# Start-up of the binary-layer prologue: input load, ScalarE warm-up and VectorE setup order

A Trainium2 kernel in raw Bass, reviewed for correctness before it was run.

## The reference

~~~python
import numpy as np
import jax
import jax.numpy as jnp
def _softmax(x, axis=-1):
    return jax.nn.softmax(x, axis=axis)
def _gelu(x):
    return jax.nn.gelu(x, approximate=True)
def _silu(x):
    return jax.nn.silu(x)
def _sigmoid(x):
    return jax.nn.sigmoid(x)
def _layernorm(x, axis=-1, eps=1e-05):
    m = jnp.mean(x, axis=axis, keepdims=True)
    v = jnp.var(x, axis=axis, keepdims=True)
    return (x - m) / jnp.sqrt(v + eps)
def _scatter_add(tgt, idx, src, axis=0):
    return tgt.at[idx].add(src)
def _segment_sum(src, seg, n):
    return jax.ops.segment_sum(src, seg, n)
kernel_name = 'mk_adj_resnorm_d4_adj_r2_ca4e2f'
def setup_inputs(seed: int=0):
    np.random.seed(seed)
    _w = jnp.asarray
    def _rec_inputs():
        import jax
        import jax.numpy as jnp
        _gk = jax.random.key(seed)
        x = -0.0002928 + 1 * jax.random.normal(jax.random.fold_in(_gk, 1), (1354, 256), jnp.float32)
        _w = (1.0 + jnp.arange(1354, dtype=jnp.float32)) ** (-0.5)
        _w = _w / _w.mean()
        _pij = jnp.clip(0.0118168 * _w[:, None] * _w[None, :], 0.0, 1.0)
        _a = jax.random.uniform(jax.random.fold_in(_gk, 2), (1354, 1354)) < _pij
        _a = jnp.logical_or(_a, jnp.eye(1354, dtype=bool))
        _af = _a.astype(jnp.float32)
        _af = _af * jax.random.uniform(jax.random.fold_in(_gk, 3), (1354, 1354), jnp.float32, 0.05, 1)
        adj = _af
        return (x, adj)
    x, adj = _rec_inputs()
    def _L0_gnn_setup():
        import jax, jax.numpy as jnp
        import numpy as np
        def _bin_sign(v):
            return jnp.sign(v)
        def _bin_sign_z(v):
            return jnp.maximum(jnp.sign(v), 0.0)
        key = jax.random.key(seed)
        k1, k2, k3 = jax.random.split(key, 3)
        N, D_IN, D_OUT = (4096, 256, 256)
        x = jax.random.normal(k1, (N, D_IN), dtype=jnp.float32)
        support = jax.random.uniform(k2, (N, N), dtype=jnp.float32)
        weight = jax.random.normal(k3, (D_OUT, D_IN), dtype=jnp.float32)
        return {'x': x, 'support': support, 'weight': weight}
    _L0_gnn_all = _L0_gnn_setup()
    _L0_gnn_in = {k: v for k, v in _L0_gnn_all.items() if k in ('weight',)}
    del _L0_gnn_all
    def _L1_gnn_setup():
        import jax, jax.numpy as jnp
        import numpy as np
        N = 3072
        D_IN = 256
        D_OUT = 256
        DENSITY = 0.005
        key = jax.random.key(seed)
        ks = jax.random.split(key, 12)
        x = jax.random.normal(ks[0], (N, D_IN), dtype=jnp.float32)
        adj_a = (jax.random.uniform(ks[1], (N, N)) < DENSITY).astype(jnp.float32)
        adj_b = (jax.random.uniform(ks[2], (N, N)) < DENSITY).astype(jnp.float32)
        W_sa = jax.random.normal(ks[3], (D_IN, D_OUT), dtype=jnp.float32) * (1.414 / np.sqrt(D_IN + D_OUT))
        a_sa = jax.random.normal(ks[4], (1, 2 * D_OUT), dtype=jnp.float32) * (1.414 / np.sqrt(1 + 2 * D_OUT))
        stdv = 1.0 / np.sqrt(D_OUT)
        W_gcnb = jax.random.uniform(ks[5], (D_IN, D_OUT), minval=-stdv, maxval=stdv, dtype=jnp.float32)
        b_gcnb = jax.random.uniform(ks[6], (D_OUT,), minval=-stdv, maxval=stdv, dtype=jnp.float32)
        s = 1.0 / np.sqrt(2 * D_IN)
        Wa = jax.random.uniform(ks[7], (1, 2 * D_IN), minval=-s, maxval=s, dtype=jnp.float32)
        ba = jax.random.uniform(ks[8], (1,), minval=-s, maxval=s, dtype=jnp.float32)
        Wb = jax.random.uniform(ks[9], (1, 2 * D_IN), minval=-s, maxval=s, dtype=jnp.float32)
        bb = jax.random.uniform(ks[10], (1,), minval=-s, maxval=s, dtype=jnp.float32)
        return {'x': x, 'adj_a': adj_a, 'adj_b': adj_b, 'W_sa': W_sa, 'a_sa': a_sa, 'W_gcnb': W_gcnb, 'b_gcnb': b_gcnb, 'Wa': Wa, 'ba': ba, 'Wb': Wb, 'bb': bb}
    _L1_gnn_all = _L1_gnn_setup()
    _L1_gnn_in = {k: v for k, v in _L1_gnn_all.items() if k in ('W_sa', 'a_sa', 'W_gcnb', 'b_gcnb', 'Wa', 'ba', 'Wb', 'bb')}
    del _L1_gnn_all
    def _L2_gnn_setup():
        import jax, jax.numpy as jnp
        import numpy as np
        N = 4096
        F_IN = 256
        F_OUT = 256
        DENSITY = 0.01
        key = jax.random.key(seed)
        k_x, k_adj, k_w, k_b = jax.random.split(key, 4)
        input_features = jax.random.normal(k_x, (N, F_IN), dtype=jnp.float32)
        adj = (jax.random.uniform(k_adj, (N, N)) < DENSITY).astype(jnp.float32)
        idx = jnp.arange(N)
        adj = adj.at[idx, idx].set(1.0)
        W = jax.random.normal(k_w, (F_IN, F_OUT), dtype=jnp.float32) / np.sqrt(F_IN)
        b = jax.random.normal(k_b, (F_OUT,), dtype=jnp.float32) * 0.01
        return {'input_features': input_features, 'adj': adj, 'W': W, 'b': b}
    _L2_gnn_all = _L2_gnn_setup()
    _L2_gnn_in = {k: v for k, v in _L2_gnn_all.items() if k in ('W', 'b')}
    del _L2_gnn_all
    def _L3_gnn_setup():
        import jax, jax.numpy as jnp
        import numpy as np
        N = 4096
        D = 256
        L = 2
        NEG_SLOPE = 0.01
        def _gat_layer(x, W, adj):
            proj = x @ W
            Wh, Ws = jnp.split(proj, 2, axis=-1)
            scores = Wh @ Ws.T
            a = jax.nn.softmax(scores, axis=-1) * adj
            out = a @ Wh
            out = out + x
            return jax.nn.leaky_relu(out, NEG_SLOPE)
        key = jax.random.key(seed)
        k1, k2, k3 = jax.random.split(key, 3)
        inputs = jax.random.normal(k1, (N, D), dtype=jnp.float32)
        adj = jax.random.randint(k2, (N, N), 0, 2).astype(jnp.float32)
        W_stack = jax.random.normal(k3, (L, D, 2 * D), dtype=jnp.float32) * (1.0 / np.sqrt(D))
        return {'inputs': inputs, 'adj': adj, 'W_stack': W_stack}
    _L3_gnn_all = _L3_gnn_setup()
    _L3_gnn_in = {k: v for k, v in _L3_gnn_all.items() if k in ('W_stack',)}
    del _L3_gnn_all
    return {'x': x, 'adj': adj, 'L0_gnn_weight': _L0_gnn_in['weight'], 'L1_gnn_W_sa': _L1_gnn_in['W_sa'], 'L1_gnn_a_sa': _L1_gnn_in['a_sa'], 'L1_gnn_W_gcnb': _L1_gnn_in['W_gcnb'], 'L1_gnn_b_gcnb': _L1_gnn_in['b_gcnb'], 'L1_gnn_Wa': _L1_gnn_in['Wa'], 'L1_gnn_ba': _L1_gnn_in['ba'], 'L1_gnn_Wb': _L1_gnn_in['Wb'], 'L1_gnn_bb': _L1_gnn_in['bb'], 'L2_gnn_W': _L2_gnn_in['W'], 'L2_gnn_b': _L2_gnn_in['b'], 'L3_gnn_W_stack': _L3_gnn_in['W_stack']}
def reference(x, adj, L0_gnn_weight, L1_gnn_W_sa, L1_gnn_a_sa, L1_gnn_W_gcnb, L1_gnn_b_gcnb, L1_gnn_Wa, L1_gnn_ba, L1_gnn_Wb, L1_gnn_bb, L2_gnn_W, L2_gnn_b, L3_gnn_W_stack):
    import jax
    import jax.numpy as jnp
    def _L0_gnn_ref(x, support, weight):
        import jax, jax.numpy as jnp
        import numpy as np
        def _bin_sign(v):
            return jnp.sign(v)
        def _bin_sign_z(v):
            return jnp.maximum(jnp.sign(v), 0.0)
        bw = _bin_sign(weight)
        ba = _bin_sign_z(x)
        xw = ba @ bw.T
        out = support @ xw
        return jax.nn.relu(out)
    def _L1_gnn_ref(x, adj_a, adj_b, W_sa, a_sa, W_gcnb, b_gcnb, Wa, ba, Wb, bb):
        import jax, jax.numpy as jnp
        import numpy as np
        N = 3072
        D_IN = 256
        D_OUT = 256
        DENSITY = 0.005
        type_sum_a = adj_a @ x
        type_sum_b = adj_b @ x
        attn_a = jax.nn.sigmoid(jnp.concatenate([type_sum_a, x], axis=1) @ Wa.T + ba)
        attn_b = jax.nn.sigmoid(jnp.concatenate([type_sum_b, x], axis=1) @ Wb.T + bb)
        h = x @ W_sa
        Hd = h.shape[1]
        s_left = h @ a_sa[0, :Hd]
        s_right = h @ a_sa[0, Hd:]
        scores = s_left[:, None] + s_right[None, :]
        e = jnp.where(adj_a != 0, jnp.exp(-jax.nn.leaky_relu(scores, 0.01)), 0.0)
        attn = e / (jnp.sum(e, axis=1, keepdims=True) + 1e-05)
        x_a = attn @ h
        x_b = adj_b @ (x @ W_gcnb) + b_gcnb
        return jax.nn.sigmoid(attn_a * x_a + attn_b * x_b)
    def _L2_gnn_ref(input_features, adj, W, b):
        import jax, jax.numpy as jnp
        import numpy as np
        N = 4096
        F_IN = 256
        F_OUT = 256
        DENSITY = 0.01
        A = (adj != 0).astype(input_features.dtype)
        hidden = input_features @ W + b
        deg = jnp.sum(A, axis=0)
        return A @ hidden / deg[:, None]
    def _L3_gnn_ref(inputs, adj, W_stack):
        import jax, jax.numpy as jnp
        import numpy as np
        N = 4096
        D = 256
        L = 2
        NEG_SLOPE = 0.01
        def _gat_layer(x, W, adj):
            proj = x @ W
            Wh, Ws = jnp.split(proj, 2, axis=-1)
            scores = Wh @ Ws.T
            a = jax.nn.softmax(scores, axis=-1) * adj
            out = a @ Wh
            out = out + x
            return jax.nn.leaky_relu(out, NEG_SLOPE)
        x = inputs
        for l in range(W_stack.shape[0]):
            x = _gat_layer(x, W_stack[l], adj)
        return x
    x = _layernorm(x + _L0_gnn_ref(x, adj, L0_gnn_weight), axis=-1)
    x = _layernorm(x + _L1_gnn_ref(x, adj, adj, L1_gnn_W_sa, L1_gnn_a_sa, L1_gnn_W_gcnb, L1_gnn_b_gcnb, L1_gnn_Wa, L1_gnn_ba, L1_gnn_Wb, L1_gnn_bb), axis=-1)
    x = _layernorm(x + _L2_gnn_ref(x, adj, L2_gnn_W, L2_gnn_b), axis=-1)
    x = _layernorm(x + _L3_gnn_ref(x, adj, L3_gnn_W_stack), axis=-1)
    return x
_drawn_inputs = setup_inputs
def setup_inputs(seed=0):
    import zlib
    import numpy as np
    out = dict(_drawn_inputs(seed))
    spreads = {}
    factors = {'L1_gnn_a_sa': 8.0, 'L1_gnn_b_gcnb': 8.0, 'L2_gnn_b': 8.0, 'L3_gnn_W_stack': 2.689}
    for name, (base, spread) in spreads.items():
        noise = np.random.default_rng([zlib.crc32(name.encode()), seed]).standard_normal(out[name].shape)
        drawn = base * np.exp(spread * noise) if base else spread * noise
        out[name] = jnp.asarray(drawn.astype(out[name].dtype))
    for name, factor in factors.items():
        out[name] = (out[name] * factor).astype(out[name].dtype)
    return out
~~~

## The kernel before

This version passed the check below.

Parts that the change does not touch are left out, as marked.

~~~python
from contextlib import ExitStack
import concourse.bass as bass
from concourse import mybir
F32 = mybir.dt.float32
BF16 = mybir.dt.bfloat16
ALU = mybir.AluOpType
ACT = mybir.ActivationFunctionType
AX = mybir.AxisListType
P = 128
BANK = 512
LN_EPS = 1e-5
ATTN_EPS = 1e-5
SLOPE = 0.01
MASKED = -3.0e38
class Count:
    def __init__(self, sem, credit=0):
        self.sem, self.credit = sem, credit
    def done(self, n):
        return n + self.credit
    def room(self, i):
        return i + 1
class Chain:
    def __init__(self, eng, sem, steps, i, taken=0):
        self.eng, self.sem, self.base, self.steps, self.n = eng, sem, i * steps, steps, taken
    def link(self, ins):
# ... lines 26 to 28 left out
        self.eng.wait_ge(self.sem, self.base + self.n)
def pipeline(eng, tiles, stages, apart=0, tail=None, left=(), extra=()):
    end = tiles - apart
    deep = max(lag for _, lag in stages)
# ... lines 33 to 39 left out
    with eng.Fori(0, (end - first) // 2) as turn:
        for d in range(2):
            step(turn * 2 + (first + d), (first + d) % 2, first, end - 1)
    if tail is None:
        for s in range(end, tiles + deep):
            step(s, s % 2, s, s)
# ... lines 46 to 55 left out
def gnn_stack(nc, x, adj, w0, w_sa, a_sa, w_gcn, b_gcn, wa, ba, wb, bb, w2, b2, w3, out):
    N, D = x.shape
    T = -(-N // P)
    FULL = N // P
    TAIL = N - FULL * P
    NP = T * P
    KD = D // P
    assert D == 2 * P and T - FULL == 1 and w3.shape[0] == 2
    CH = [(c, min(c + BANK, N)) for c in range(0, N, BANK)]
    EB = BANK // P
    def kk(k):
        return P if k < FULL else TAIL
    ctx = ExitStack()
    with ctx:
        ctx.enter_context(nc.allow_non_contiguous_dma(reason="weight vectors as columns"))
        def sb(name, shape, dt=F32):
            return ctx.enter_context(nc.sbuf_tensor(name, shape, dt))
        def sem(name, credit=0):
            s = Count(ctx.enter_context(nc.semaphore(name)), credit)
# ... lines 75 to 77 left out
        adjT = sb("adjT", [P, T, NP])
        x_all = sb("x_all", [P, T, D])
        feats = sb("feats", [P, T, 2, D + 2])
        xs = sb("xs", [P, 2, D])
# ... lines 82 to 88 left out
        Wcol = sb("Wcol", [P, KD, 6])
        nwl = sb("nwl", [P, KD])
        WLb = sb("WLb", [P, KD, P])
        W2 = sb("W2", [P, KD, D])
        W3 = sb("W3", [P, 2, KD, 2 * D])
        b1b = sb("b1b", [P, D])
        b2b = sb("b2b", [P, D])
        babb = sb("babb", [P, 2])
        hbab = sb("hbab", [P, 2])
        hattn = sb("hattn", [P, T, 2])
        nsr = sb("nsr", [P, T, 1])
        nsl = sb("nsl", [P, NP])
        deg = sb("deg", [P, T])
        pad_deg = sb("pad_deg", [P, T])
        nhalf = sb("nhalf", [P, 1])
        stats = sb("stats", [P, 2, 6])
        mv = sb("mv", [P, 2, 2])
        veps = sb("veps", [P, 2, 1])
        rstd = sb("rstd", [P, 2, 1])
        att_in = sb("att_in", [P, 2, 2])
        att_t = sb("att_t", [P, 2, 2])
        att = sb("att", [P, 2, 2])
        den = sb("den", [P, 2, 1])
        rden = sb("rden", [P, 2, 1])
        idle = sb("idle", [P, 1])
        idle_act = sb("idle_act", [P, 1])
        idle_pool = sb("idle_pool", [P, 1])
        negmax = sb("negmax", [P, 2, 1])
        esum = sb("esum", [P, 2, 1])
        SLOT = T * D * 4
        arena = sb("arena", [P, 7 * T * D])
        base = nc.sbuf_base - 7 * SLOT
        def at(name, slot, shape, dt=F32, skip=0):
            return nc.alloc_sbuf_tensor_at(name, shape, dt, offset=base + slot * SLOT + skip)
        adj_rows = at("adj_rows", 0, [P, 2, NP])
        HALF = SLOT // 2
        rest = at("rest", 1, [P, T, P])
        hi = at("hi", 2, [P, 2, T, P], BF16)
        mid = at("mid", 2, [P, 2, T, P], BF16, HALF)
        lo = at("lo", 3, [P, 2, T, P], BF16)
        xw = at("xw", 3, [P, T, D], BF16, HALF)
        adjTs = at("adjTs", 0, [P, 2, T, P])
        escore = at("escore", 1, [P, 2, T, P])
        eT = at("eT", 3, [P, 2, T, P])
        hid = at("hid", 4, [P, T, 3, D], BF16)
        maskT = at("maskT", 2, [P, 2, T, P], BF16)
        signs = at("signs", 2, [P, 2, N], BF16, HALF)
        probs = at("probs", 2, [P, 2, NP])
        probsT = at("probsT", 3, [P, 2, T, P])
        xT = [at("xT0", 0, [P, KD, NP]), at("xT1", 1, [P, KD, NP])]
        W3T = at("W3T", 6, [P, 2, KD, D])
        x1 = at("x1", 6, [P, T, D])
        w0n = at("w0n", 4, [P, KD, D])
        KB = 2 * KD * D
        w0s = at("w0s", 6, [P, KD, D], BF16)
        w0neg = at("w0neg", 6, [P, KD, D], BF16, 2 * KB)
        w0T = at("w0T", 6, [P, KD, D], BF16, KB)
        pos = at("pos", 5, [P, T, D], BF16)
        posT = at("posT", 5, [P, KD, NP], BF16, HALF)
        a_b = at("a_b", 6, [P, 2 * D], F32, 4 * KB)
        dots = at("dots", 6, [P, D], F32, 8 * KB)
        hidden = at("hidden", 6, [P, 2, D], F32, 4 * KB)
        h_rest = at("h_rest", 6, [P, 2, D], F32, 6 * KB)
        psum = ctx.enter_context(nc.psum_tensor("psum", [P, 8, BANK], F32))
        Wh = [feats[:, :, 0, 0:D], feats[:, :, 1, 0:D]]
        def bank(b, lo_=0, hi_=BANK):
            return psum[:, b, lo_:hi_]
        def bankb(b):
            return psum[:, b, :].bitcast(BF16)
        adj_in_tail = sem("adj_in_tail")
        adj_in = [sem("adj_in_even"), sem("adj_in_odd")]
        x_first_in = sem("x_first_in")
        x_in, w0_in, w_in, a_in, col_in = sem("x_in"), sem("w0_in"), sem("w_in"), sem("a_in"), sem("col_in")
        late_in = sem("late_in")
        pads_zero = sem("pads_zero")
        out_done = [sem("out_done_even", 16), sem("out_done_odd", 16)]
        dve_setup, consts_ready = sem("dve_setup"), sem("consts_ready")
        ident_ready, w0_signed, w0T_ps, w0T_ready = sem("ident_ready"), sem("w0_signed"), sem("w0T_ps"), sem("w0T_ready")
        cols_ready = sem("cols_ready")
        pos_ready, pos_ps, posT_ready, xw_ps, xw_ready = (
            sem("pos_ready"), sem("pos_ps"), sem("posT_ready"), sem("xw_ps"), sem("xw_ready"))
        class Phase:
            def __init__(s, n):
                s.agg_done = sem(n + "_agg_done", 2)
                s.acc_read = sem(n + "_acc_read", 2)
                s.fin_chain = sem(n + "_fin_chain")
                s.var_ready = sem(n + "_var_ready")
                s.rstd_ready = sem(n + "_rstd_ready")
                s.xs_ready = sem(n + "_xs_ready")
                s.x_stored = sem(n + "_x_stored", 2)
                s.xs_turned = sem(n + "_xs_turned", 2)
                s.xT_ready = sem(n + "_xT_ready", 1)
                s.proj_done = sem(n + "_proj_done", 2)
                s.proj_ready = sem(n + "_proj_ready", 1)
        A, B, C, D1, D2 = (Phase(n) for n in ("binary", "attn", "mean", "gat1", "gat2"))
        BANKS_T = -(-T // EB)
# ... lines 185 to 205 left out
                s.last_bank = sem(n + "_last_bank")
        G = [Gat("g1"), Gat("g2")]
        block = ctx.enter_context(nc.Block())
        def credits(eng, *cs):
            for c in cs:
                eng.sem_inc(c.sem, c.credit)
        def parts(engine, c, i, p):
            whole, rest_h = hidden[:, p:p + 1, :], h_rest[:, p:p + 1, :]
            c.link(engine.tensor_copy(hid[:, bass.ds(i, 1), 0, :], whole))
            carry(engine)
            c.link(engine.tensor_tensor(rest_h, whole, hid[:, bass.ds(i, 1), 0, :], ALU.subtract))
            c.link(engine.tensor_copy(hid[:, bass.ds(i, 1), 1, :], rest_h))
            carry(engine)
            return engine.tensor_tensor(hid[:, bass.ds(i, 1), 2, :], rest_h, hid[:, bass.ds(i, 1), 1, :], ALU.subtract)
        def carry(engine):
            if engine is nc.gpsimd:
                nc.gpsimd.tensor_tensor(idle_pool[:, :], nhalf[:, :], nhalf[:, :], ALU.add)
        @block.sync
        def _(sp):
            def load_rows(i, p):
                sp.wait_ge(adjT_turned.sem, (i + 1) * BANKS_T)
                sp.dma_start(adj_rows[:, p, 0:N], adj[i * P:(i + 1) * P, :] if isinstance(i, int) else
                             adj[bass.ds(i * P, P), :]).then_inc(adj_in[p].sem, 16)
            load_rows(0, 0)
            sp.dma_start(x_all[:, 0:EB, :], x[0:EB * P, :].rearrange("(t p) d -> p t d", p=P)).then_inc(x_first_in.sem, 16)
            sp.dma_start(x_all[:, EB:FULL, :], x[EB * P:FULL * P, :].rearrange("(t p) d -> p t d", p=P)).then_inc(x_in.sem, 16)
            sp.wait_ge(pads_zero.sem, 1)
            sp.dma_start(x_all[0:64, FULL, :], x[FULL * P:FULL * P + 64, :]).then_inc(x_in.sem, 16)
            sp.dma_start(x_all[64:TAIL, FULL, :], x[FULL * P + 64:N, :]).then_inc(x_in.sem, 16)
            load_rows(1, 1)
            with sp.Fori(0, FULL // 2 - 1) as pair:
                load_rows(pair * 2 + 2, 0)
                load_rows(pair * 2 + 3, 1)
            sp.wait_ge(adjT_turned.sem, (FULL + 1) * BANKS_T)
            sp.dma_start(adj_rows[0:64, 0, 0:N], adj[FULL * P:FULL * P + 64, :]).then_inc(adj_in_tail.sem, 16)
            sp.dma_start(adj_rows[64:TAIL, 0, 0:N], adj[FULL * P + 64:N, :]).then_inc(adj_in_tail.sem, 16)
            def store(i, p):
                sp.wait_ge(D2.xs_ready.sem, D2.xs_ready.done(i + 1))
                sp.dma_start(out[bass.ds(i * P, P), :], xs[:, p, :]).then_inc(out_done[p].sem, 16)
            with sp.Fori(0, FULL // 2) as pair:
                store(pair * 2, 0)
                store(pair * 2 + 1, 1)
            sp.wait_ge(D2.xs_ready.sem, D2.xs_ready.done(T))
            sp.dma_start(out[FULL * P:N, :], xs[0:TAIL, 0, :]).then_inc(out_done[0].sem, 16)
            sp.wait_ge(out_done[0].sem, 16 * (T + 1) // 2 + out_done[0].credit)
            sp.wait_ge(out_done[1].sem, 16 * (T // 2) + out_done[1].credit)
        @block.gpsimd
        def _(pool):
            credits(pool, hid_split, A.x_stored, B.x_stored, C.x_stored, D1.x_stored)
            nc.gpsimd.memset(ident[:, :], 0.0).then_inc(pool_chain.sem, 1)
            nc.gpsimd.memset(identb[:, :], 0.0).then_inc(pool_chain.sem, 1)
            nc.gpsimd.memset(nhalf[:, :], -0.5).then_inc(consts_ready.sem, 1)
            pool.wait_ge(pool_chain.sem, 2)
            for m in (ident, identb):
# ... lines 260 to 262 left out
            for n, w in enumerate((wa, wb)):
                for half in range(2):
                    for k in range(KD):
                        c = (half * KD + k) * P
                        pool.dma_start(Wcol[:, k, 2 * half + n:2 * half + n + 1],
                                       w[:, c:c + P].rearrange("a p -> p a")).then_inc(col_in.sem, 16)
            pool.dma_start(babb[:, 0:1], ba.partition_broadcast(P)).then_inc(col_in.sem, 16)
# ... lines 270 to 273 left out
            for l in range(2):
                pool.dma_start(W3[:, l, :, :], w3[l].rearrange("(k p) n -> p k n", p=P)).then_inc(late_in.sem, 16)
            pool.wait_ge(consts_ready.sem, 1)
            def rsqrt(ph):
                def stage(i, p):
                    pool.wait_ge(ph.var_ready.sem, ph.var_ready.done(i + 1))
                    nc.gpsimd.tensor_tensor(rstd[:, p, :], veps[:, p, :], nhalf[:, :], ALU.pow).then_inc(ph.rstd_ready.sem, 1)
                return stage
            def store_x(ph, dst):
                def stage(i, p):
                    pool.wait_ge(ph.xs_ready.sem, ph.xs_ready.done(i + 1))
                    nc.gpsimd.tensor_copy(dst[:, bass.ds(i, 1), :], xs[:, p:p + 1, :]).then_inc(ph.x_stored.sem, 1)
                return stage
            pipeline(pool, T, [(rsqrt(A), 2), (store_x(A, x_all), 2)])
            def split_hidden(i, p):
                if isinstance(i, int) and i == T - 1:
                    return
                pool.wait_ge(B.proj_ready.sem, B.proj_ready.done(i + 1))
                parts(nc.gpsimd, Chain(pool, hid_chain.sem, 3, i), i, p).then_inc(hid_split.sem, 1)
            pipeline(pool, T, [(rsqrt(B), 2), (store_x(B, x_all), 2), (split_hidden, 3)])
            pipeline(pool, T, [(rsqrt(C), 2), (store_x(C, x_all), 2)])
            pipeline(pool, T, [(store_x(D1, x1), 0)])
            pipeline(pool, T, [(rsqrt(D2), 0)])
        @block.scalar
        def _(act):
# ... lines 299 to 302 left out
            act.dma_start(W1[:, :, D:2 * D], w_sa.rearrange("(k p) n -> p k n", p=P)).then_inc(w_in.sem, 16)
            def xT_evac(ph, b, whole=None):
                def stage(i, p):
                    act.wait_ge(ph.xs_turned.sem, ph.xs_turned.done(i + 1))
                    if whole is not None:
                        nc.scalar.activation(whole[:, :, bass.ds(i * P, P)], bank(b, 0, D).rearrange("p (k n) -> p k n", k=KD),
                                             ACT.Copy)
                    act.wait_ge(ph.proj_done.sem, ph.proj_done.room(i))
                    nc.scalar.activation(xTs[:, p, :, :], bank(b, 0, D).rearrange("p (k n) -> p k n", k=KD),
                                         ACT.Copy).then_inc(ph.xT_ready.sem, 1)
                return stage
            def adj_evac(i, p):
                act.wait_ge(A.agg_done.sem, A.agg_done.room(i))
                for g in range(BANKS_T):
                    k0, k1 = g * EB, min(g * EB + EB, T)
                    act.wait_ge(adjT_turned.sem, adjT_turned.done(i * BANKS_T + g + 1))
                    src = bank(g, 0, (k1 - k0) * P).rearrange("p (k n) -> p k n", n=P)
                    nc.scalar.activation(adjT[:, k0:k1, bass.ds(i * P, P)], src, ACT.Copy)
                    last = nc.scalar.activation(hi[:, p, k0:k1, :], src, ACT.Copy)
                    last.then_inc(adjT_banks_read.sem, 1)
            def middle_bits(i, p):
                act.wait_ge(rest_ready.sem, i + 1)
                act.wait_ge(A.agg_done.sem, A.agg_done.room(i))
                nc.scalar.activation(mid[:, p, :, :], rest[:, :, :], ACT.Copy).then_inc(mid_ready.sem, 1)
            act.wait_ge(consts_ready.sem, 1)
            nc.scalar.activation(idle_act[:, :], nhalf[:, :], ACT.Copy)
            adj_evac(0, 0)
            act.wait_ge(w0T_ps.sem, 1)
            nc.scalar.activation(w0T[:, :, :], bankb(7)[:, 0:KD * D].rearrange("p (k n) -> p k n", k=KD),
                                 ACT.Copy).then_inc(w0T_ready.sem, 1)
            middle_bits(0, 0)
            for g in range(BANKS_T):
                t0, t1 = g * EB, min(g * EB + EB, T)
                act.wait_ge(pos_ps.sem, g + 1)
                nc.scalar.activation(posT[:, :, t0 * P:t1 * P],
                                     bankb(5 + g).rearrange("p (k n) -> p k n", k=KD)[:, :, 0:(t1 - t0) * P],
                                     ACT.Copy).then_inc(posT_ready.sem, 1)
            def copy_adj(i, p):
                if isinstance(i, int) and i == 0:
                    act.wait_ge(adjT_turned.sem, adjT_turned.done(BANKS_T * T))
                act.wait_ge(aggz_done.sem, aggz_done.room(i))
                nc.scalar.activation(adjTs[:, p, :, :], adjT[:, :, bass.ds(i * P, P)], ACT.Copy).then_inc(bprep_adj.sem, 1)
            xT_a = xT_evac(A, 5)
            pipeline(act, T, [(xT_a, 3), (after_first(adj_evac), 0), (after_first(middle_bits), 0)],
                     tail=[(xT_a, T - 3), (xT_a, T - 2), (copy_adj, 0), (xT_a, T - 1)], extra=[(copy_adj, 0)])
            def exp_scores(i, p):
                act.wait_ge(bprep_score.sem, i + 1)
                act.wait_ge(B.agg_done.sem, B.agg_done.room(i))
                nc.scalar.activation(eT[:, p, :, :], escore[:, p, :, :], ACT.Exp).then_inc(bprep_exp.sem, 1)
            def gates(i, p):
# ... lines 353 to 356 left out
            def w3T_evac(l, _):
                if l == 1:
                    act.wait_ge(m3_ps.sem, 1)
                for half, b in ((0, 6), (1, 4)):
                    act.wait_ge(w3_turned.sem, 2 * l + half + 1)
                    nc.scalar.activation(W3T[:, half, :, :], bank(b).rearrange("p (k n) -> p k n", k=KD),
                                         ACT.Copy).then_inc(w3T_ready.sem, 1)
            def m3_evac(l, _):
                act.wait_ge(m3_ps.sem, l + 1)
                nc.scalar.activation(M3[:, l, :, :], bank(1).rearrange("p (k n) -> p k n", k=KD),
                                     ACT.Copy).then_inc(m3_ready.sem, 1)
            xT_b = xT_evac(B, 5)
            pipeline(act, T, [(after_first(copy_adj), 0), (gates, 2), (xT_b, 3), (exp_scores, 0)],
# ... lines 370 to 372 left out
            def proj_evac(ph, wh):
                def stage(i, p):
                    act.wait_ge(ph.proj_done.sem, ph.proj_done.done(i + 1))
                    nc.scalar.activation(wh[:, bass.ds(i, 1), :], bank(7, 0, D).unsqueeze(1), ACT.Copy).then_inc(ph.proj_ready.sem, 1)
                return stage
            class q_evac:
                def __init__(self, g):
                    self.g = g
                def evac(self, i, p, b):
                    act.wait_ge(self.g.q_done.sem, i + 1)
                    act.wait_ge(self.g.scores_done.sem, self.g.scores_done.room(i))
                    nc.scalar.activation(Qs[:, p, :, :], bank(b, 0, D).rearrange("p (m n) -> p m n", m=KD),
                                         ACT.Copy).then_inc(self.g.Qs_ready.sem, 1)
                def start(self, i, p):
                    self.evac(0, 0, 2)
# ... lines 388 to 413 left out
        def _(dve):
            credits(dve, A.acc_read, B.acc_read, C.acc_read, D1.acc_read, D2.acc_read,
                    A.proj_ready, B.proj_ready, G[0].max_ready, G[1].max_ready, G[0].probsT_ready, G[1].probsT_ready)
            for o in out_done:
                dve.sem_inc(o.sem, o.credit)
            nc.vector.memset(x_all[:, FULL, :], 0.0).then_inc(dve_setup.sem, 1)
            dve.wait_ge(dve_setup.sem, 1)
            nc.vector.memset(adj_rows[:, :, N:NP], 0.0).then_inc(pads_zero.sem, 1)
            nc.vector.memset(feats[:, :, 1, D:D + 2], 1.0)
            nc.vector.memset(WLb[:, :, :], 0.0).then_inc(dve_setup.sem, 1)
            nc.vector.memset(pad_deg[:, :], 0.0).then_inc(dve_setup.sem, 1)
            dve.wait_ge(dve_setup.sem, 3)
            nc.vector.memset(pad_deg[:, FULL:T], 1.0).then_inc(dve_setup.sem, 1)
            dve.wait_ge(dve_setup.sem, 4)
            nc.vector.memset(pad_deg[0:TAIL, FULL:T], 0.0).then_inc(dve_setup.sem, 1)
            dve.wait_ge(w0_in.sem, 16)
            nc.vector.tensor_scalar(w0neg[:, :, :], w0n[:, :, :], 0.0, None, ALU.is_lt).then_inc(dve_setup.sem, 1)
            dve.wait_ge(dve_setup.sem, 6)
            nc.vector.scalar_tensor_tensor(out=w0s[:, :, :], in0=w0n[:, :, :], scalar=0.0, in1=w0neg[:, :, :],
                                           op0=ALU.is_gt, op1=ALU.subtract).then_inc(w0_signed.sem, 1)
            def rest_bits(i, p):
                if isinstance(i, int) and i == 0:
                    pass
                else:
                    dve.wait_ge(lo_ready.sem, i)
                for g in range(BANKS_T):
                    k0, k1 = g * EB, min(g * EB + EB, T)
                    dve.wait_ge(adjT_banks_read.sem, adjT_banks_read.done(BANKS_T * i + g + 1))
                    last = nc.vector.tensor_tensor(rest[:, k0:k1, :], adjT[:, k0:k1, bass.ds(i * P, P)], hi[:, p, k0:k1, :],
                                                   ALU.subtract)
                last.then_inc(rest_ready.sem, 1)
            def lower_bits(i, p):
                dve.wait_ge(mid_ready.sem, i + 1)
                nc.vector.tensor_tensor(lo[:, p, :, :], rest[:, :, :], mid[:, p, :, :], ALU.subtract).then_inc(lo_ready.sem, 1)
            dve.wait_ge(x_first_in.sem, 16)
            nc.vector.tensor_scalar(pos[:, 0:EB, :], x_all[:, 0:EB, :], 0.0, None, ALU.is_gt).then_inc(pos_ready.sem, 1)
            rest_bits(0, 0)
            dve.wait_ge(x_in.sem, 48)
            for t0 in range(EB, T, EB):
                t1 = min(t0 + EB, T)
                nc.vector.tensor_scalar(pos[:, t0:t1, :], x_all[:, t0:t1, :], 0.0, None, ALU.is_gt).then_inc(pos_ready.sem, 1)
            lower_bits(0, 0)
            for t0 in range(0, T, 2):
                t1 = min(t0 + 2, T)
                dve.wait_ge(xw_ps.sem, t0 // 2 + 1)
                nc.vector.tensor_copy(xw[:, t0:t1, :], bank(t0 // 2, 0, (t1 - t0) * D).rearrange("p (t n) -> p t n", n=D))\
                    .then_inc(xw_ready.sem, 1)
            dve.wait_ge(a_in.sem, 16)
            dve.wait_ge(w_in.sem, 16 * 2)
            for half, dst in ((0, nwl), (1, None)):
                for k in range(KD):
                    acc = nwl[:, k:k + 1] if half == 0 else Wcol[:, k, 4:5]
                    nc.vector.tensor_tensor_reduce(out=dots[:, :], in0=W1[:, k, D:2 * D],
                                                   in1=a_b[:, half * D:(half + 1) * D], scale=-1.0, scalar=0.0,
                                                   op0=ALU.mult, op1=ALU.add, accum_out=acc).then_inc(dve_setup.sem, 1)
                    dve.wait_ge(dve_setup.sem, 7 + half * KD + k)
            for k in range(KD):
                nc.vector.tensor_scalar(WLb[:, k, :], WLb[:, k, :], nwl[:, k:k + 1], None, ALU.add)
            dve.wait_ge(col_in.sem, 16 * 10)
            nc.vector.tensor_scalar(hbab[:, :], babb[:, :], 0.5, None, ALU.mult).then_inc(cols_ready.sem, 1)
            dve.wait_ge(cols_ready.sem, 1)
            def norm_stats(ph, i, p, c):
                c.link(nc.vector.bn_stats(stats[:, p, :], vbuf[:, p, :]))
                nc.vector.memset(idle[:, :], 0.0)
                c.link(nc.vector.bn_aggr(mv[:, p, :], stats[:, p, :]))
                nc.vector.tensor_scalar(veps[:, p, :], mv[:, p, 1:2], LN_EPS, None, ALU.add).then_inc(ph.var_ready.sem, 1)
            def norm_apply(ph, free):
                def stage(i, p):
                    free(i, p)
                    dve.wait_ge(ph.rstd_ready.sem, i + 1)
                    nc.vector.tensor_scalar(xs[:, p, :], vbuf[:, p, :], mv[:, p, 0:1], rstd[:, p, :], ALU.subtract,
                                            ALU.mult).then_inc(ph.xs_ready.sem, 1)
                return stage
            def xs_free(ph):
                def free(i, p):
                    dve.wait_ge(ph.xs_turned.sem, ph.xs_turned.room(i))
                    dve.wait_ge(ph.x_stored.sem, ph.x_stored.room(i))
                return free
            def finish_a(i, p):
                c = Chain(dve, A.fin_chain.sem, 3, i)
                dve.wait_ge(A.agg_done.sem, A.agg_done.done(i + 1))
                ins = nc.vector.scalar_tensor_tensor(out=vbuf[:, p:p + 1, :], in0=bank(3 + p, 0, D).unsqueeze(1), scalar=0.0,
                                                     in1=x_all[:, bass.ds(i, 1), :], op0=ALU.max, op1=ALU.add)
                c.link(ins)
                norm_stats(A, i, p, c)
# ... lines 499 to 516 left out
            EARLY = T - 4
# ... lines 518 to 528 left out
            def scores_b(i, p):
                dve.wait_ge(score_chain.sem, i * 2 + 1)
                if isinstance(i, int) and i == 0:
                    dve.wait_ge(A.proj_ready.sem, A.proj_ready.done(FULL))
                    add_scores(i, p, range(EARLY, FULL))
                    evac_a(T - 1, (T - 1) % 2)
                    dve.wait_ge(A.proj_ready.sem, A.proj_ready.done(T))
                    last = add_scores(i, p, [FULL])
                else:
                    last = add_scores(i, p, range(T))
                Chain(dve, score_chain.sem, 2, i, 1).link(last)
                nc.vector.scalar_tensor_tensor(out=escore[:, p, :, :], in0=escore[:, p, :, :], scalar=SLOPE,
                                               in1=escore[:, p, :, :], op0=ALU.mult, op1=ALU.min).then_inc(bprep_score.sem, 1)
            def finish_b(i, p):
                c = Chain(dve, B.fin_chain.sem, 10, i)
# ... lines 544 to 547 left out
                dve.wait_ge(B.agg_done.sem, B.agg_done.done(i + 1))
                c.link(nc.vector.tensor_scalar(den[:, p, :], bank(2 + p, D, D + 1), ATTN_EPS, None, ALU.add))
                c.link(nc.vector.reciprocal(rden[:, p, :], den[:, p, :]))
                dve.wait_ge(att_ready.sem, i + 1)
                c.link(nc.vector.tensor_scalar(att[:, p, :], att_t[:, p, :], 0.5, 0.5, ALU.mult, ALU.add))
                c.link(nc.vector.tensor_scalar(vbuf[:, p, :], vbuf[:, p, :], att[:, p, 1:2], None, ALU.mult))
                c.link(nc.vector.tensor_tensor(rden[:, p, :], rden[:, p, :], att[:, p, 0:1], ALU.mult))
                nc.vector.scalar_tensor_tensor(out=vbuf[:, p, :], in0=bank(2 + p, 0, D), scalar=rden[:, p, :], in1=vbuf[:, p, :],
                                               op0=ALU.mult, op1=ALU.add).then_inc(gate_in_ready.sem, 1)
            def finish_b2(i, p):
                c = Chain(dve, B.fin_chain.sem, 10, i, 6)
                dve.wait_ge(gate_ready.sem, i + 1)
                c.link(nc.vector.tensor_scalar(vbuf[:, p, :], vbuf[:, p, :], 0.5, 0.5, ALU.mult, ALU.add))
                c.link(nc.vector.tensor_tensor(vbuf[:, p:p + 1, :], vbuf[:, p:p + 1, :], x_all[:, bass.ds(i, 1), :], ALU.add))
                norm_stats(B, i, p, c)
            def evac_b(i, p):
# ... lines 564 to 569 left out
            def mask_tile(i, p):
                nc.vector.tensor_scalar(maskT[:, p, :, :], adjT[:, :, bass.ds(i * P, P)], 0.0, None,
                                        ALU.not_equal).then_inc(mask_ready.sem, 1)
            def mask(i, p):
# ... lines 574 to 583 left out
            def finish_c(i, p):
# ... lines 585 to 590 left out
                c.link(nc.vector.scalar_tensor_tensor(out=vbuf[:, p:p + 1, :], in0=bank(3 + p, 0, D).unsqueeze(1), scalar=r,
                                                      in1=x_all[:, bass.ds(i, 1), :], op0=ALU.mult, op1=ALU.add))
                norm_stats(C, i, p, c)
            apply_c = norm_apply(C, xs_free(C))
            pipeline(dve, T, [(finish_c, 2), (mask, 0), (apply_c, 2)])
            nc.vector.memset(probs[:, :, N:NP], 0.0).then_inc(pads_zero.sem, 1)
            def turn_evac(g):
                def stage(i, p):
                    dve.wait_ge(g.turned.sem, g.turned.done(i + 1))
                    if isinstance(i, int) and i == T - 1:
                        for b in range(BANKS_T):
                            k0, k1 = b * EB, min(b * EB + EB, T)
                            nc.vector.tensor_tensor(probsT[:, p, k0:k1, :], bank(3 + b, 0, (k1 - k0) * P).rearrange("p (k n) -> p k n", n=P),
                                                    adjT[:, k0:k1, bass.ds(i * P, P)], ALU.mult).then_inc(g.last_bank.sem, 1)
# ... lines 605 to 620 left out
            def out_d1(i, p):
                gat_out(D1, Chain(dve, D1.fin_chain.sem, 1, i), i, p, x_all)
            def finish_d1(i, p):
                dve.wait_ge(D1.acc_read.sem, D1.acc_read.done(i + 1))
# ... lines 625 to 635 left out
            def finish_d2(i, p):
                c = Chain(dve, D2.fin_chain.sem, 5, i, 1)
                dve.wait_ge(D2.acc_read.sem, D2.acc_read.done(i + 1))
                c.link(nc.vector.scalar_tensor_tensor(out=vbuf[:, p, :], in0=vbuf[:, p, :], scalar=SLOPE, in1=vbuf[:, p, :],
                                                      op0=ALU.mult, op1=ALU.max))
                c.link(nc.vector.tensor_tensor(vbuf[:, p:p + 1, :], vbuf[:, p:p + 1, :], x_all[:, bass.ds(i, 1), :], ALU.add))
                norm_stats(D2, i, p, c)
            apply_d = norm_apply(D2, out_free)
# ... lines 644 to 648 left out
        def _(pe):
# ... lines 650 to 655 left out
            def adj_turn(i, p):
                if isinstance(i, int) and i == FULL:
                    pe.wait_ge(adj_in_tail.sem, 32)
                else:
                    pe.wait_ge(adj_in[p].sem, (i - p) * 8 + 16)
                for g in range(BANKS_T):
                    pe.wait_ge(adjT_banks_read.sem, i * BANKS_T + g + 1)
                    for k in range(g * EB, min(g * EB + EB, T)):
                        last = nc.tensor.transpose(bank(g, (k % EB) * P, (k % EB) * P + P), adj_rows[:, p, k * P:(k + 1) * P],
                                                   ident[:, :])
                    last.then_inc(adjT_turned.sem, 1)
# ... lines 667 to 675 left out
            for g in range(BANKS_T):
                t0, t1 = g * EB, min(g * EB + EB, T)
                pe.wait_ge(pos_ready.sem, g + 1)
                for t in range(t0, t1):
                    for k in range(KD):
                        c = k * EB * P + (t - t0) * P
                        last = nc.tensor.transpose(bankb(5 + g)[:, c:c + P], pos[:, t, k * P:(k + 1) * P], identb[:, :])
                last.then_inc(pos_ps.sem, 1)
            pe.wait_ge(adjT_banks_read.sem, adjT_banks_read.done(BANKS_T))
            for t in range(T):
                if t % EB == 0:
                    pe.wait_ge(posT_ready.sem, t // EB + 1)
                for k in range(KD):
                    last = nc.tensor.matmul(bank(t // 2, (t % 2) * D, (t % 2 + 1) * D), posT[:, k, t * P:(t + 1) * P], w0T[:, k, :],
                                            start=(k == 0), stop=(k == KD - 1))
                if t % 2 or t == T - 1:
                    last.then_inc(xw_ps.sem, 1)
            pe.wait_ge(xw_ready.sem, BANKS_T)
            def turn_x(ph, b, bank_free=None):
                def stage(i, p):
                    pe.wait_ge(ph.xs_ready.sem, i + 1)
                    if bank_free is None:
                        pe.wait_ge(ph.xT_ready.sem, ph.xT_ready.room(i))
                    else:
# ... lines 700 to 704 left out
            def agg_a(i, p):
                pe.wait_ge(lo_ready.sem, i + 1)
                if isinstance(i, int) and i == 0:
                    pe.wait_ge(xw_ready.sem, -(-T // 2))
                if not (isinstance(i, int) and i < 2):
                    pe.wait_ge(A.xs_ready.sem, i - 1)
                for k in range(T):
                    for part in (hi, mid, lo):
                        last = nc.tensor.matmul(bank(3 + p, 0, D), part[0:kk(k), p, k, :], xw[0:kk(k), k, :],
                                                start=(k == 0 and part is hi), stop=(k == T - 1 and part is lo))
                last.then_inc(A.agg_done.sem, 1)
# ... lines 716 to 728 left out
            def agg_z(i, p):
                if isinstance(i, int) and i == 0:
                    pe.wait_ge(A.proj_ready.sem, A.proj_ready.done(FULL))
                pe.wait_ge(bprep_adj.sem, i + 1)
                if not (isinstance(i, int) and i < 2):
                    pe.wait_ge(gate_in_ready.sem, i - 1)
                for k in range(T):
                    if k == FULL and isinstance(i, int) and i == 0:
                        pe.wait_ge(A.proj_ready.sem, A.proj_ready.done(T))
                    last = nc.tensor.matmul(bank(p, 0, D + 2), adjTs[0:kk(k), p, k, :], feats[0:kk(k), k, 0, :],
# ... lines 739 to 746 left out
            def proj_b(i, p):
# ... lines 748 to 751 left out
                last.then_inc(B.proj_done.sem, 1)
            def agg_c(i, p, ks=None):
                first_tile = isinstance(i, int) and i == 0
                pe.wait_ge(mask_ready.sem, i + 1)
# ... lines 756 to 771 left out
            def turn_w3(l, _):
# ... lines 773 to 775 left out
                for half, b in ((0, 6), (1, 4)):
                    if l == 1:
                        pe.wait_ge(w3T_ready.sem, half + 1)
                    for e in range(KD):
                        for k in range(KD):
# ... lines 781 to 807 left out
            class scores:
# ... lines 809 to 835 left out
                def start(self, b, _):
                    if b == 0:
                        pe.wait_ge(self.g.Qs_ready.sem, 1)
                    pe.wait_ge(self.ph.xT_ready.sem, self.ph.xT_ready.done(min(-(-CH[b][1] // P), T)))
                    last = self.chunk(b, 0, 0)
                    if b == len(CH) - 1:
# ... lines 842 to 866 left out
            def agg_d(ph, g, wh):
                def stage(i, p):
# ... lines 869 to 872 left out
                    for k in range(T):
                        if last_tile and k % EB == 0:
                            pe.wait_ge(g.last_bank.sem, k // EB + 1)
                        last = nc.tensor.matmul(bank(6, 0, D), probsT[0:kk(k), p, k, :], wh[0:kk(k), k, :],
                                                start=(k == 0), stop=(k == T - 1))
# ... lines 878 to 892 left out
_INS = ['x', 'adj', 'L0_gnn_weight', 'L1_gnn_W_sa', 'L1_gnn_a_sa', 'L1_gnn_W_gcnb', 'L1_gnn_b_gcnb', 'L1_gnn_Wa',
        'L1_gnn_ba', 'L1_gnn_Wb', 'L1_gnn_bb', 'L2_gnn_W', 'L2_gnn_b', 'L3_gnn_W_stack']
def kernel(**inputs):
# ... lines 896 to 901 left out
    for name in _INS:
        a = _np.ascontiguousarray(inputs[name])
        arrays[f"in_{name}_dram"] = a
        args.append(nc.dram_tensor(f"in_{name}_dram", a.shape, _mybir.dt.from_np(a.dtype), kind="ExternalInput").ap())
    out = nc.dram_tensor("out_0_dram", inputs["x"].shape, _mybir.dt.float32, kind="ExternalOutput").ap()
# ... lines 907 to 910 left out
~~~

## The change

The change simplifies and reorders the start of the four-layer GNN kernel. All full row tiles of `x` arrive in one DMA counted on `x_in`, so the separate `x_first_in` path for the first four tiles goes, and VectorE takes the signs of all tiles in one loop after `rest_bits(0, 0)`. The throw-away ScalarE activation and its buffer `idle_act` are dropped. The attention-vector dot products and the `WLb` fill move ahead of the `xw` evacuation, so that VectorE does them while TensorE is still transposing `pos` and multiplying by `w0T`.

~~~diff
--- before.py
+++ after.py
@@ -110,9 +110,8 @@
         att = sb("att", [P, 2, 2])
         den = sb("den", [P, 2, 1])
         rden = sb("rden", [P, 2, 1])
         idle = sb("idle", [P, 1])
-        idle_act = sb("idle_act", [P, 1])
         idle_pool = sb("idle_pool", [P, 1])
         negmax = sb("negmax", [P, 2, 1])
         esum = sb("esum", [P, 2, 1])
         SLOT = T * D * 4
@@ -156,9 +155,8 @@
         def bankb(b):
             return psum[:, b, :].bitcast(BF16)
         adj_in_tail = sem("adj_in_tail")
         adj_in = [sem("adj_in_even"), sem("adj_in_odd")]
-        x_first_in = sem("x_first_in")
         x_in, w0_in, w_in, a_in, col_in = sem("x_in"), sem("w0_in"), sem("w_in"), sem("a_in"), sem("col_in")
         late_in = sem("late_in")
         pads_zero = sem("pads_zero")
         out_done = [sem("out_done_even", 16), sem("out_done_odd", 16)]
@@ -226,10 +224,9 @@
                 sp.wait_ge(adjT_turned.sem, (i + 1) * BANKS_T)
                 sp.dma_start(adj_rows[:, p, 0:N], adj[i * P:(i + 1) * P, :] if isinstance(i, int) else
                              adj[bass.ds(i * P, P), :]).then_inc(adj_in[p].sem, 16)
             load_rows(0, 0)
-            sp.dma_start(x_all[:, 0:EB, :], x[0:EB * P, :].rearrange("(t p) d -> p t d", p=P)).then_inc(x_first_in.sem, 16)
-            sp.dma_start(x_all[:, EB:FULL, :], x[EB * P:FULL * P, :].rearrange("(t p) d -> p t d", p=P)).then_inc(x_in.sem, 16)
+            sp.dma_start(x_all[:, 0:FULL, :], x[0:FULL * P, :].rearrange("(t p) d -> p t d", p=P)).then_inc(x_in.sem, 16)
             sp.wait_ge(pads_zero.sem, 1)
             sp.dma_start(x_all[0:64, FULL, :], x[FULL * P:FULL * P + 64, :]).then_inc(x_in.sem, 16)
             sp.dma_start(x_all[64:TAIL, FULL, :], x[FULL * P + 64:N, :]).then_inc(x_in.sem, 16)
             load_rows(1, 1)
@@ -323,10 +320,8 @@
             def middle_bits(i, p):
                 act.wait_ge(rest_ready.sem, i + 1)
                 act.wait_ge(A.agg_done.sem, A.agg_done.room(i))
                 nc.scalar.activation(mid[:, p, :, :], rest[:, :, :], ACT.Copy).then_inc(mid_ready.sem, 1)
-            act.wait_ge(consts_ready.sem, 1)
-            nc.scalar.activation(idle_act[:, :], nhalf[:, :], ACT.Copy)
             adj_evac(0, 0)
             act.wait_ge(w0T_ps.sem, 1)
             nc.scalar.activation(w0T[:, :, :], bankb(7)[:, 0:KD * D].rearrange("p (k n) -> p k n", k=KD),
                                  ACT.Copy).then_inc(w0T_ready.sem, 1)
@@ -444,32 +439,30 @@
                 last.then_inc(rest_ready.sem, 1)
             def lower_bits(i, p):
                 dve.wait_ge(mid_ready.sem, i + 1)
                 nc.vector.tensor_tensor(lo[:, p, :, :], rest[:, :, :], mid[:, p, :, :], ALU.subtract).then_inc(lo_ready.sem, 1)
-            dve.wait_ge(x_first_in.sem, 16)
-            nc.vector.tensor_scalar(pos[:, 0:EB, :], x_all[:, 0:EB, :], 0.0, None, ALU.is_gt).then_inc(pos_ready.sem, 1)
             rest_bits(0, 0)
             dve.wait_ge(x_in.sem, 48)
-            for t0 in range(EB, T, EB):
+            for t0 in range(0, T, EB):
                 t1 = min(t0 + EB, T)
                 nc.vector.tensor_scalar(pos[:, t0:t1, :], x_all[:, t0:t1, :], 0.0, None, ALU.is_gt).then_inc(pos_ready.sem, 1)
             lower_bits(0, 0)
-            for t0 in range(0, T, 2):
-                t1 = min(t0 + 2, T)
-                dve.wait_ge(xw_ps.sem, t0 // 2 + 1)
-                nc.vector.tensor_copy(xw[:, t0:t1, :], bank(t0 // 2, 0, (t1 - t0) * D).rearrange("p (t n) -> p t n", n=D))\
-                    .then_inc(xw_ready.sem, 1)
             dve.wait_ge(a_in.sem, 16)
             dve.wait_ge(w_in.sem, 16 * 2)
-            for half, dst in ((0, nwl), (1, None)):
+            for half in range(2):
                 for k in range(KD):
                     acc = nwl[:, k:k + 1] if half == 0 else Wcol[:, k, 4:5]
                     nc.vector.tensor_tensor_reduce(out=dots[:, :], in0=W1[:, k, D:2 * D],
                                                    in1=a_b[:, half * D:(half + 1) * D], scale=-1.0, scalar=0.0,
                                                    op0=ALU.mult, op1=ALU.add, accum_out=acc).then_inc(dve_setup.sem, 1)
                     dve.wait_ge(dve_setup.sem, 7 + half * KD + k)
             for k in range(KD):
                 nc.vector.tensor_scalar(WLb[:, k, :], WLb[:, k, :], nwl[:, k:k + 1], None, ALU.add)
+            for t0 in range(0, T, 2):
+                t1 = min(t0 + 2, T)
+                dve.wait_ge(xw_ps.sem, t0 // 2 + 1)
+                nc.vector.tensor_copy(xw[:, t0:t1, :], bank(t0 // 2, 0, (t1 - t0) * D).rearrange("p (t n) -> p t n", n=D))\
+                    .then_inc(xw_ready.sem, 1)
             dve.wait_ge(col_in.sem, 16 * 10)
             nc.vector.tensor_scalar(hbab[:, :], babb[:, :], 0.5, None, ALU.mult).then_inc(cols_ready.sem, 1)
             dve.wait_ge(cols_ready.sem, 1)
             def norm_stats(ph, i, p, c):
~~~

## The check

The check is the build for the chip, then a run in the instruction-level simulator with its race detector on. The run must end, and the outputs must be finite and agree with the reference within bounds. The ways it can end:

A. it passes
B. a data race: two accesses to the same memory (SBUF, PSUM or DRAM) that nothing orders, a PSUM bank conflict among them
C. a semaphore race: a wait that different increments can meet, or an increment or clear that is not ordered with a wait and can change what the wait sees
D. deadlock or hang: instructions wait on each other for ever, whether the build finds the cycle, the simulator stops, or the run times out
E. NaN or inf turns up in an output or on the way
F. wrong values: finite, but they differ from the reference by more than the check allows
G. a read of memory that was never written or still holds another tile's data, or an access out of bounds
H. the build refuses the kernel: no space, an operand or instruction that the hardware rules do not allow, or a check of the builder such as low-precision accumulation
I. the chip stops the program with an error

## The review, before the run

Sizes: N=1354, T=11, FULL=10, TAIL=74, EB=4, BANKS_T=3, KD=2.

**Start-up cycle (most risk).** VectorE now gives `pos_ready` only after `rest_bits(0, 0)`. That step needs ScalarE's `adj_evac(0, 0)`, which needs TensorE's first `adj_turn`.
- If TensorE waited for `pos_ready` before turning adjacency tile 0, the engines would hang. The call is in omitted lines, but its place can be bounded.
- Before the change, ScalarE already ran `adj_evac(0, 0)`, `w0T`, `middle_bits(0, 0)` and then the `posT` copies. The `xw` matmuls wait on `posT_ready`, so the tile-0 turn must precede them.
- Between the `pos` transposes and those matmuls only `pe.wait_ge(adjT_banks_read.sem, adjT_banks_read.done(BANKS_T))` stands. The turn therefore sits before the `pos` loop, and there is no cycle.

**Dots before the `xw` copies.** VectorE now waits `a_in` ≥ 16 and `w_in` ≥ 32 before serving `xw_ps`.
- The visible W1 load stands at the head of the ScalarE block.
- The `a_b` load is not shown. The visible GpSimd start-up has no wait on VectorE, and `a_b`'s bytes have no early user to wait for.
- TensorE stops at `pe.wait_ge(xw_ready.sem, BANKS_T)` a little longer, but nothing VectorE needs first lies behind that wait.

**Slot 6 aliasing, with KB=1024 bytes.** `w0s` is 0–1024, `w0T` 1024–2048, `w0neg` 2048–3072, `a_b` 4096–6144 and `dots` 8192–9216. The earlier dots cannot touch weights TensorE still reads. `hidden` covers `a_b`, but it belongs to the second layer. `W3T` comes in that layer's tail, and `x1` is later still.

**`dve_setup` counts.** The increments are the `x_all` memset 1, `WLb` 2, `pad_deg` 3, 4 and 5, and `w0neg` 6. The four reductions give 7 to 10, matching `7 + half * KD + k`. `nwl` is complete before the `WLb` add, and the `WLb` memset was covered by the wait for 3.

**`x_in`.** One DMA for tiles 0–9 plus two tail DMAs give 3 × 16 = 48, and the wait is for 48, the full total. The Trainium skill's "DMA: Bandwidth & Descriptors" says only the full increment shows the data landed, and no wait uses a partial count. The merged DMA covers tiles 0–9. Only tile 10 is memset, and its two loads still follow `sp.wait_ge(pads_zero.sem, 1)`.

**`pos_ready`.** The loop from 0 in steps of 4 gives 0–4, 4–8 and 8–11, so three increments against waits of 1, 2 and 3. Each now comes later than or at its old place, so no order is lost.

**PSUM.** The `xw` copies still read banks 0–5 with six `xw_ready` increments. `adj_turn` into banks 0–2 waits for 3, and `agg_a` into 3 and 4 waits for 6. Bank 5 passes from `pos` to `xw` under `posT_ready` ≥ 3. The bank 7 handover from `w0T` to `pos` did not depend on the moved instructions.

**ScalarE without `consts_ready`.** The wait protected the removed read of `nhalf`. `adj_evac` has its own wait on `adjT_turned`. The GpSimd wait before `rsqrt` remains. Per the Trainium skill's "ScalarE: Activation LUTs", the compiler inserts table loads, so the dropped activation carries no value.

**`WLb`, `Wcol[:, :, 4]` and `hbab`.** The `cols_ready` increment remains after all of them in VectorE order, so consumers keep their guarantee.

**Allocation.** Removing four bytes per partition moves `base`, but it is computed from `nc.sbuf_base` right after the arena. The arena is 78,848 bytes, a multiple of 32 and larger than any small padding, so aliases stay inside it with at least 4-byte alignment.

**Numerics.** The same operations run on the same operands.

**Least trust.** The omitted lines deserve the least trust. A remaining use of `idle_act` or `x_first_in` would stop the build. The changed lines remove all their visible use sites.

A 93%, B 2%, C 1%, D 2%, E 0.3%, F 0.5%, G 0.5%, H 0.6%, I 0.1%

Forecast: A.

## The result

The version passed the check.

## Which parts matter

Each of these was run through the same check:

- the change without its part at lines 456 to 472 (from `for t0 in range(0, T, 2):`) of the kernel before: passed the check

## Why

The check passed for the whole change. It also passed with the part from `for t0 in range(0, T, 2):` left out, which leaves the `xw` copies in their old place ahead of the dot products. The merged `x` load, the single `pos` loop and the dropped ScalarE warm-up therefore hold with either order. The new order was run only together with them.

**Signs after `rest_bits(0, 0)`.** In the earlier version, which passed, TensorE's second and third waits in `pe.wait_ge(pos_ready.sem, g + 1)` were already met only after `rest_bits(0, 0)`. Only the first wait is newly held behind it. `rest_bits(0, 0)` needs ScalarE's `adj_evac(0, 0)`, which needs TensorE's turn of adjacency tile 0. ScalarE runs `adj_evac(0, 0)` before its `posT` copies, and the `xw` matmuls wait for those copies. The turn must therefore come before these matmuls. The printed code from the `pos` loop to the matmuls contains no turn, so it comes before the `pos` loop. TensorE passes the turn first and there is no cycle.

**Counts.** `for t0 in range(0, T, EB):` with T = 11 and EB = 4 gives three increments of `pos_ready`, against waits for 1, 2 and 3. Had the loop kept its start at EB after the separate first part was removed, only two increments would come. The signs of tiles 0 to 3 would never be written, and TensorE would lack the third increment that its loop waits for (not run).

On `x_in` there is one large load and two tail loads, so 48 is the full total at `dve.wait_ge(x_in.sem, 48)`. The earlier version also had three loads on `x_in`, with its first tiles on `x_first_in`. Keeping a fourth load on `x_in` with a wait of 48 would have made the wait a partial count (not run).

**Dot products before the `xw` copies.** `dve_setup` stands at 6 once `w0neg` is counted. The four reductions raise it to 10, and each wait is `7 + half * KD + k`. No other increment of `dve_setup` was moved across them, so the numbers keep their meaning. The `WLb` fill reads `nwl` after these waits.

In slot 6, `dots` begins at byte 8192 and `a_b` occupies 4096 to 6144. `w0s`, `w0T` and `w0neg` end at 3072. Running the reductions while TensorE still uses `w0T` cannot overwrite it. Had `dots` overlapped bytes 1024 to 2048, its writes would have raced with those matmuls (not run).

**The delayed copies.** TensorE waits at `pe.wait_ge(xw_ready.sem, BANKS_T)`, and `agg_a` waits for six. VectorE still makes six copies, each after its own `xw_ps` count. What it newly waits for before them is the `a_in` and `w_in` loads and its own `dve_setup`. Since the run ended, none of these loads depends on an `xw` copy.

**Consumers of the prepared columns.** `cols_ready` is still incremented after both the reductions and the `WLb` fill.

**The dropped wait on `consts_ready`.** On ScalarE the one printed read it guarded was that of `nhalf`, which went with it. `adj_evac` has its own wait on `adjT_turned`, and GpSimd keeps its own `consts_ready` wait before `rsqrt`.

The evidence does not settle speed. It also does not show the exact line that hands bank 7 from `w0T` to the `pos` transposes, which stands in left-out code. The changed lines do not alter that relation: the third `pos_ready` increment followed `rest_bits(0, 0)` before as well.

## On a chip

The pass does not show what the new start-up order costs or saves in time on a chip; nothing shown measures it. The Trainium skill's page "ScalarE: Activation LUTs" says the compiler places the needed table load before an activation, so dropping the idle activation should leave results alone, but when the load's few microseconds are paid is open.

## The review in hindsight

The forecast was right. The deciding step was the argument that TensorE's turn of adjacency tile 0 must stand before the `pos` loop: it used ScalarE's printed order and the fact that the earlier version passed, so the left-out lines did not have to be guessed. The byte offsets in slot 6 and the `dve_setup` count of 7 to 10 closed two of the risks of the reordering.

A shorter proof was at hand. In the earlier code the second and third `pos_ready` increments already followed `rest_bits(0, 0)`, so a turn placed after the `pos` loop would have hung the old version too.

One statement is thinner than it sounds. "The visible W1 load stands at the head of the ScalarE block" covers one load, while `dve.wait_ge(w_in.sem, 16 * 2)` needs two completions. The passing run, and not that sentence, shows that both arrive without help from an `xw` copy.

## What to carry to other kernels

When work moves within one engine's stream, list what the engine now waits for before its next signal, and check that no producer of those waits needs that signal first. A version that passed bounds the order of unseen code: if a wait there was already met only after some step, the work that this step needs from the waiting engine cannot stand behind that wait. When two loads or two loops are merged, recount increments against every wait, and where several DMAs can be in flight together on one semaphore, make the wait use their full total. When work starts earlier, compare byte ranges with every alias still in use.
